# GNN layer kernel: second transpose of the far-window node pipeline moved from PE/PSUM to a DRAM round trip with VectorE block transposes, plus pool and gather-split adjustments

A Trainium2 kernel in Tile, reviewed for correctness before it was run.

## The reference

~~~python
import numpy as np
import jax
import jax.numpy as jnp
def _softmax(x, axis=-1):
    return jax.nn.softmax(x, axis=axis)
def _gelu(x):
    return jax.nn.gelu(x, approximate=True)
def _silu(x):
    return jax.nn.silu(x)
def _sigmoid(x):
    return jax.nn.sigmoid(x)
def _layernorm(x, axis=-1, eps=1e-05):
    m = jnp.mean(x, axis=axis, keepdims=True)
    v = jnp.var(x, axis=axis, keepdims=True)
    return (x - m) / jnp.sqrt(v + eps)
def _scatter_add(tgt, idx, src, axis=0):
    return tgt.at[idx].add(src)
def _segment_sum(src, seg, n):
    return jax.ops.segment_sum(src, seg, n)
kernel_name = 'mk_gnn_preln_d1_gnn_r8_3109e3'
def setup_inputs(seed: int=0):
    np.random.seed(seed)
    _w = jnp.asarray
    def _rec_inputs():
        import jax
        import jax.numpy as jnp
        _gk = jax.random.key(seed)
        x = -0.0003713 + 1 * jax.random.normal(jax.random.fold_in(_gk, 1), (6250, 256), jnp.float32)
        _s = jax.random.randint(jax.random.fold_in(_gk, 2), (100000,), 0, 6250, jnp.int32)
        _d = jax.random.randint(jax.random.fold_in(_gk, 3), (100000,), 0, 6250, jnp.int32)
        _loop = jnp.arange(6250, dtype=jnp.int32)
        src = jnp.concatenate([_s, _d, _loop])
        dst = jnp.concatenate([_d, _s, _loop])
        _o = jnp.argsort(dst, stable=True)
        src = src[_o]
        dst = dst[_o]
        edge_attr_65 = 0.000166551 + 1.00014 * jax.random.normal(jax.random.fold_in(_gk, 11), (206250, 65), jnp.float32)
        return (x, src, dst, edge_attr_65)
    x, src, dst, edge_attr_65 = _rec_inputs()
    def _L0_gnn_setup():
        import jax, jax.numpy as jnp
        import numpy as np
        N_NODES = 6250
        N_EDGES = 100000
        D = 256
        F_EDGE = 64
        LN_EPS = 1e-05
        key = jax.random.key(seed)
        ks = jax.random.split(key, 12)
        s = 0.05
        return {'x': jax.random.normal(ks[0], (N_NODES, D), jnp.float32), 'edge_index': jax.random.randint(ks[1], (2, N_EDGES), 0, N_NODES, jnp.int64), 'edge_attr': jax.random.normal(ks[2], (N_EDGES, F_EDGE + 1), jnp.float32), 'W_e1': jax.random.normal(ks[3], (D, F_EDGE), jnp.float32) * s, 'b_e1': jnp.zeros((D,), jnp.float32), 'W_e2': jax.random.normal(ks[4], (D, D), jnp.float32) * s, 'b_e2': jnp.zeros((D,), jnp.float32), 'W_le': jax.random.normal(ks[5], (D, D), jnp.float32) * s, 'b_le': jnp.zeros((D,), jnp.float32), 'W_g1': jax.random.normal(ks[6], (D, D), jnp.float32) * s, 'b_g1': jnp.zeros((D,), jnp.float32), 'ln_g': jnp.ones((D,), jnp.float32), 'ln_b': jnp.zeros((D,), jnp.float32), 'W_g2': jax.random.normal(ks[7], (D, D), jnp.float32) * s, 'b_g2': jnp.zeros((D,), jnp.float32)}
    _L0_gnn_all = _L0_gnn_setup()
    _L0_gnn_in = {k: v for k, v in _L0_gnn_all.items() if k in ('W_e1', 'b_e1', 'W_e2', 'b_e2', 'W_le', 'b_le', 'W_g1', 'b_g1', 'ln_g', 'ln_b', 'W_g2', 'b_g2')}
    del _L0_gnn_all
    return {'x': x, 'src': src, 'dst': dst, 'edge_attr_65': edge_attr_65, 'L0_gnn_W_e1': _L0_gnn_in['W_e1'], 'L0_gnn_b_e1': _L0_gnn_in['b_e1'], 'L0_gnn_W_e2': _L0_gnn_in['W_e2'], 'L0_gnn_b_e2': _L0_gnn_in['b_e2'], 'L0_gnn_W_le': _L0_gnn_in['W_le'], 'L0_gnn_b_le': _L0_gnn_in['b_le'], 'L0_gnn_W_g1': _L0_gnn_in['W_g1'], 'L0_gnn_b_g1': _L0_gnn_in['b_g1'], 'L0_gnn_ln_g': _L0_gnn_in['ln_g'], 'L0_gnn_ln_b': _L0_gnn_in['ln_b'], 'L0_gnn_W_g2': _L0_gnn_in['W_g2'], 'L0_gnn_b_g2': _L0_gnn_in['b_g2']}
def reference(x, src, dst, edge_attr_65, L0_gnn_W_e1, L0_gnn_b_e1, L0_gnn_W_e2, L0_gnn_b_e2, L0_gnn_W_le, L0_gnn_b_le, L0_gnn_W_g1, L0_gnn_b_g1, L0_gnn_ln_g, L0_gnn_ln_b, L0_gnn_W_g2, L0_gnn_b_g2):
    import jax
    import jax.numpy as jnp
    def _L0_gnn_ref(x, edge_index, edge_attr, W_e1, b_e1, W_e2, b_e2, W_le, b_le, W_g1, b_g1, ln_g, ln_b, W_g2, b_g2):
        import jax, jax.numpy as jnp
        import numpy as np
        N_NODES = 6250
        N_EDGES = 100000
        D = 256
        F_EDGE = 64
        LN_EPS = 1e-05
        polarity = jnp.clip(edge_attr[:, 0:1], 0.0, 1.0)
        raw = edge_attr[:, 1:]
        e = jax.nn.relu(raw @ W_e1.T + b_e1) @ W_e2.T + b_e2
        gated = e * (polarity + 0.01)
        edge_emb = gated @ W_le.T + b_le
        src, dst = (edge_index[0], edge_index[1])
        msg = jax.nn.relu(x[src] + edge_emb)
        aggr = jax.ops.segment_sum(msg, dst, num_segments=x.shape[0])
        h = (x + aggr) @ W_g1.T + b_g1
        mu = jnp.mean(h, axis=-1, keepdims=True)
        var = jnp.mean(jnp.square(h - mu), axis=-1, keepdims=True)
        hn = (h - mu) * jax.lax.rsqrt(var + LN_EPS) * ln_g + ln_b
        return jax.nn.relu(hn) @ W_g2.T + b_g2
    edge_index = jnp.stack([src, dst])
    h = jnp.maximum(_layernorm(x, axis=-1), 0.0)
    x = x + _L0_gnn_ref(h, edge_index, edge_attr_65, L0_gnn_W_e1, L0_gnn_b_e1, L0_gnn_W_e2, L0_gnn_b_e2, L0_gnn_W_le, L0_gnn_b_le, L0_gnn_W_g1, L0_gnn_b_g1, L0_gnn_ln_g, L0_gnn_ln_b, L0_gnn_W_g2, L0_gnn_b_g2)
    return x
_drawn_inputs = setup_inputs
def setup_inputs(seed=0):
    import zlib
    import numpy as np
    out = dict(_drawn_inputs(seed))
    spreads = {'L0_gnn_b_e1': (0.0, 2.0),
     'L0_gnn_b_e2': (0.0, 0.445),
     'L0_gnn_b_le': (0.0, 0.1),
     'L0_gnn_b_g1': (0.0, 2.0),
     'L0_gnn_ln_g': (1.0, 0.2),
     'L0_gnn_ln_b': (0.0, 0.1),
     'L0_gnn_b_g2': (0.0, 0.1)}
    factors = {'edge_attr_65': 4.079, 'L0_gnn_W_e1': 4.893}
    for name, (base, spread) in spreads.items():
        noise = np.random.default_rng([zlib.crc32(name.encode()), seed]).standard_normal(out[name].shape)
        drawn = base * np.exp(spread * noise) if base else spread * noise
        out[name] = jnp.asarray(drawn.astype(out[name].dtype))
    for name, factor in factors.items():
        out[name] = (out[name] * factor).astype(out[name].dtype)
    return out
~~~

## The kernel before

This version passed the check below.

Parts that the change does not touch are left out, as marked.

~~~python
from collections import deque
from contextlib import ExitStack
import concourse.bass as bass
import concourse.tile as tile
from concourse import mybir
from concourse.masks import make_identity, make_lower_triangular
from concourse._compat import with_exitstack
F32 = mybir.dt.float32
I32 = mybir.dt.int32
AF = mybir.ActivationFunctionType
ALU = mybir.AluOpType
AX = mybir.AxisListType
PSUM = bass.MemoryType.PSUM
DRAM = bass.MemoryType.DRAM
P = 128
N = 6250
D = 256
F = 64
E = 206250
EPS = 1e-5
NW = -(-N // P)
S = 4
L = 6
W = 32
GE = S * L * P
NF = E // GE
NB = NF * L + 1
NT = NB * S
NG = NF + 1
NP = -(-NB // 2)
FAR = NG - 2
MARGIN = 768
DEG = E // N
LEAD = 22
BANKS = 8
RAW = 10
HG = 15 + RAW
GU = 2 * L
KEPT = 2 * GU
EVERY = 5 * GU
ROWS = 4
BY_ROW = 5
SEEDS = 3
FILL = 3
APART = 6
FEW = KEPT // 4
QUIET = (GU - 1, 0)
GATES = {0: (-1, 3), 2: (-1, 5), 4: (-1, 6), 6: (-1, 8), 8: (-1, 9), 10: (-1, 10), 12: (-1, 12), 14: (-1, 15), 16: (-1, 17), 18: (-1, 18), 20: (0, 1), 22: (0, 2)}
RING = L
CH = 4
AHEAD = 10
CLEAR = 4
# ... lines 53 to 72 left out
def spread_out(p):
    m = p - p % 16
    return [(a, b) for a, b in ((0, m), (m, p)) if a < b]
def rows(ap, t, p, n):
    return ap[t * P:t * P + p * n, :].rearrange("(t p) d -> p t d", p=p)
@with_exitstack
def gnn_kernel(ctx: ExitStack, tc: tile.TileContext, x, src_c, src_r, dst_c, dst_r, pol_c, raw_t, w_e1t, w_e2,
               w_let, w_g1t, w_g2t, vec_c, row_v, x_t, out):
    nc = tc.nc
    const = ctx.enter_context(tc.tile_pool(name="const", bufs=1))
    dram = ctx.enter_context(tc.tile_pool(name="dram", bufs=1, space=DRAM))
    hb_d = dram.tile([N, D], F32, name="hb_d")
    st_d = dram.tile([NW, 2, P], F32, name="st_d")
    sum_d = dram.tile([N + W, 2, D], F32, name="sum_d")
    zero_d = dram.tile([P, 2, D], F32, name="zero_d")
    def load(name, shape, src, eng):
        t = const.tile(shape, src.dtype, name=name)
        eng.dma_start(out=t, in_=src)
        return t
    def vec(w_t):
        return w_t.rearrange("(c p) n -> p c n", p=P)
    ident = const.tile([P, P], F32, name="ident")
    eps_t = const.tile([P, 1], F32, name="eps_t")
    zero_c = const.tile([P, 1], F32, name="zero_c")
    we1_s = const.tile([P, D], F32, name="we1_s")
    wc_s = const.tile([P, 2, D], F32, name="wc_s")
    bc_s = const.tile([P, 2, D], F32, name="bc_s")
    src_s = const.tile([P, NT], I32, name="src_s")
    pol_s = const.tile([P, NT], F32, name="pol_s")
    rel = const.tile([P, NT], F32, name="rel")
    base_b = const.tile([P, NG, S], F32, name="base_b")
    rowid = const.tile([P, NG], F32, name="rowid")
    rs_s = const.tile([P, NW], F32, name="rs_s")
    nm_s = const.tile([P, NW], F32, name="nm_s")
    iota_w = const.tile([P, W], F32, name="iota_w")
    iota_p = const.tile([P, P], F32, name="iota_p")
    mid = const.tile([P, NG], F32, name="mid")
    ones = const.tile([P, P], F32, name="ones")
    bad_i = const.tile([1, 1], I32, name="bad_i")
    def behind(ins, other):
        if other is not None:
            tc.add_manual_dep(ins.ins, other.ins.name, mybir.DependencyInfo(
                mybir.DependencyClass.Sync, mybir.DependencyReason.DATA), reason="one wait for several")
    def apart_from(ins, *others):
        for other in others:
            if other is not None:
                tc.declare_no_dep(ins.ins, other.ins, reason="what is waited for has waited for it")
    def row_stats(pool, p, t, row_of, mv=None):
        if mv is None:
            mv = pool.tile([P, t, 2], F32, name=f"mv{t}")
        for i in range(t):
            st = pool.tile([P, 6], F32, name="st")
# ... lines 125 to 130 left out
    def finish_nodes(nd, ps, w, n):
        r = w * P
        def turn(a, pool=nd, name="aT"):
# ... lines 134 to 137 left out
            aT = pool.tile([P, 2, P], F32, name=name)
            if n == P:
                ps.read(nc.scalar.activation(aT, pt[:, 0, :].rearrange("p (c n) -> p c n", c=2), AF.Copy))
            else:
                for c in range(2):
                    nc.scalar.activation(aT[:, c, :n], pt[:, 0, c * P:c * P + n], AF.Copy)
            return aT
        def first(aT, bias_by_pe=False):
            ph = ps()
            if bias_by_pe:
                nc.tensor.matmul(ph[:n, 0, :], ones[0:1, :n], bg1_b[0:1], start=True, stop=False)
            for c in range(2):
                z = nc.tensor.matmul(ph[:n, 0, :], aT[:, c, :n], wg1_s[:, c, :], start=c == 0 and not bias_by_pe,
                                     stop=c == 1)
            ps.wrote(z)
            hs = nd.tile([P, D], F32, name="hs")
            if bias_by_pe:
                hb = ph[:, 0, :]
            else:
                hb = hs
                ps.read(nc.vector.tensor_add(hs[:n], ph[:n, 0, :], bg1_b[:n]))
            return hs, hb, row_stats(nd, n, 1, lambda i: hb[:n])
        def root(hs):
            hs, hb, mv = hs
            rs = nd.tile([P, 1], F32, name="rs1")
            nc.scalar.activation(rs[:n], mv[:n, :, 1], AF.Sqrt, bias=eps_t[:n])
            return hs, hb, mv, rs
        def scaled(hs):
            hs, hb, mv, rs = hs
            nc.vector.reciprocal(rs[:n], rs[:n])
            nc.vector.tensor_scalar(hs[:n], hb[:n], mv[:n, 0, 0:1], rs[:n], op0=ALU.subtract, op1=ALU.mult)
            return hs
        def second(hs):
            pt = ps()
            for c in range(2):
                z = nc.tensor.transpose(pt[:, 0, c * P:c * P + n], hs[:n, c * P:(c + 1) * P], ident[:n, :n])
            ps.wrote(z)
            nT = nd.tile([P, 2, P], F32, name="nT")
            for c in range(2):
                a = nc.scalar.activation(nT[:, c, :n], pt[:, 0, c * P:c * P + n], AF.Relu, bias=lnb_s[:, c:c + 1],
                                         scale=lng_s[:, c:c + 1])
            ps.read(a)
            return nT, a
        def third(nT, xt):
            nT, a = nT
            po = ps()
            for c in range(2):
                z = nc.tensor.matmul(po[:n, 0, :], nT[:, c, :n], wg2_s[:, c, :], start=c == 0, stop=c == 1)
                if c == 0:
                    behind(z, a)
            ps.wrote(z)
            ot = nd.tile([P, D], F32, name="ot")
            ps.read(nc.vector.tensor_add(ot[:n], po[:n, 0, :], xt[:n]))
            for i, (a, b) in enumerate(spread_out(n)):
                eng = nc.scalar if i else nc.sync
                eng.dma_start(out=out[bass.ds(r + a, b - a), :], in_=ot[a:b])
        def load_x():
            xt = nd.tile([P, D], F32, name="xt3")
            for a, b in spread_out(n):
                nc.sync.dma_start(out=xt[a:b], in_=x[bass.ds(r + a, b - a), :])
            return xt
        def offset(xt):
            nc.vector.scalar_tensor_tensor(xt[:n], xt[:n], zero_c[:n], bg2_b[:n], op0=ALU.add, op1=ALU.add)
        return turn, first, root, scaled, second, third, load_x, offset
    NU = 2 * NB
    fast = ExitStack()
    fast.enter_context(tc.manual_schedule())
    with fast:
        big = ExitStack()
        ld = big.enter_context(tc.tile_pool(name="ld", bufs=2))
        sel_p = big.enter_context(tc.tile_pool(name="sel", bufs=1))
        e1_p = big.enter_context(tc.tile_pool(name="e1", bufs=1))
        msg_p = big.enter_context(tc.tile_pool(name="msg", bufs=1))
        hx_p = big.enter_context(tc.tile_pool(name="hx", bufs=1))
        psz = big.enter_context(tc.tile_pool(name="psz", bufs=1, space=PSUM))
        raw, fours, sel, e1, hg, msg, ms = {}, {}, {}, {}, {}, {}, {}
        features = [e1_p.tile([P, 2, 512], F32, name=f"e1{i}") for i in range(RING)]
        evictions = {}
        places = [hx_p.tile([P, 2, D], F32, name=f"hx{i}") for i in range(RAW)]
        kept = [msg_p.tile([P, 2, D], F32, name=f"msg{i}") for i in range(KEPT)]
        select_in = [sel_p.tile([P, L * S, W], F32, name=f"sel{i}") for i in range(2)]
        users, formerly = {}, {}
        class Bank:
            def __init__(self, tile):
                self.tile, self.held, self.whole, self.last = tile, False, False, 0
                self.reader = self.writer = None
        class Banks:
            def __init__(self):
                self.all = [Bank(psz.tile([P, 2, D], F32, name=f"pz{i}")) for i in range(BANKS)]
                self.uses = 0
                self.any = False
            def take(self, whole, of=None):
                free = [b for b in self.all if not b.held and (of is None or b.whole == of)]
                if not free:
                    return None
                bank = min(free, key=lambda b: b.last)
                self.touch(bank)
                bank.whole = whole
# ... lines 236 to 239 left out
            def __call__(self):
                self.now = None if self.any else self.take(False, False)
                self.now = self.now or self.take(False)
                self.now.reader = self.now.writer = None
# ... lines 244 to 250 left out
        def load_pair(q):
# ... lines 252 to 254 left out
            if k == 0:
                fours[t] = ld.tile([P, 2, 512], F32, name="raw")
# ... lines 257 to 344 left out
        def turn_of(u):
# ... lines 346 to 351 left out
            elif u < NF * GU - GU:
                if u % GU == GU - 1:
                    for i in range(1, 1 + L // 2):
                        first_layer(q + i)
                    load_until((q + 1 + L // 2) // 2 + 1)
                    sums(True)
            elif u % 4 == 1:
                if u == NU - 9:
                    first_layer(NP - 1)
                if u > NU - 10:
                    sums(False)
        def forward(u, between=lambda: None):
            edge_part(u)
            between()
# ... lines 366 to 371 left out
        for _ in range(9):
            nc.tensor.matmul(ps()[:, 0, :P], ones, ones, start=True, stop=True)
        make_identity(nc, ident)
        warm = const.tile([P, 1], F32, name="warm")
        nc.scalar.activation(warm, eps_t, AF.Sqrt, bias=eps_t)
        nc.scalar.dma_start(out=we1_s, in_=w_e1t)
        src_0 = const.tile([P, 2 * RAW], I32, name="src_0")
        mv_0 = const.tile([P, 2 * RAW, 2], F32, name="mv_0")
        rs_0 = const.tile([P, 2 * RAW], F32, name="rs_0")
        nm_0 = const.tile([P, 2 * RAW], F32, name="nm_0")
        nc.scalar.dma_start(out=src_0, in_=src_c[:, :2 * RAW])
        vecs = load("vecs", [P, 8], vec_c, nc.scalar)
        be1_s, be2_s, lng_s, lnb_s = (vecs[:, 2 * i:2 * i + 2] for i in range(4))
        load_pair(0)
        early = ExitStack()
        w0 = early.enter_context(tc.tile_pool(name="w0", bufs=1))
        wle_s = w0.tile([P, 2, D], F32, name="wle_s")
        nc.sync.dma_start(out=wle_s, in_=vec(w_let))
        we2_s = w0.tile([P, 2, D], F32, name="we2_s")
        nc.scalar.dma_start(out=we2_s, in_=vec(w_e2))
        nc.gpsimd.iota(iota_w, pattern=[[1, W]], base=0, channel_multiplier=0, allow_small_or_imprecise_dtypes=True)
        nc.gpsimd.iota(iota_p, pattern=[[1, P]], base=0, channel_multiplier=0, allow_small_or_imprecise_dtypes=True)
        nc.gpsimd.iota(mid, pattern=[[GE, NG]], base=GE // 2, channel_multiplier=0, allow_small_or_imprecise_dtypes=True)
        p32 = const.tile([P, 1], F32, name="p32")
        for j in range(S):
            nc.gpsimd.iota(p32[j * W:(j + 1) * W], pattern=[[0, 1]], base=0, channel_multiplier=1,
                           allow_small_or_imprecise_dtypes=True)
        raw_rows = iter((u, i) for u in range(RAW) for i in range(2))
        def rows_of_x(n):
# ... lines 401 to 403 left out
                nc.gpsimd.indirect_dma_start(
                    out=hg[u][:, i, :], out_offset=None, in_=x,
                    in_offset=bass.IndirectOffsetOnAxis(ap=src_0[:, 2 * u + i:2 * u + i + 1], axis=0))
        rows_of_x(8)
        full = NF * L * S
        dst_f = w0.tile([P, NT], F32, name="dst_f")
        be2_b = w0.tile([P, 2, P], F32, name="be2_b")
        with tc.tile_pool(name="p1", bufs=4) as p1, tc.tile_pool(name="p1x", bufs=11) as p1x:
            parts = list(chunks())
            xts, mvs = {}, {}
            units = iter(range(LEAD))
            def load_rows(k, halves=1):
                if k < len(parts):
                    t0, p, t = parts[k]
                    xts[k] = p1x.tile([P, CH, D], F32, name="xt")
                    h = t // halves
                    for i in range(halves):
                        for a, b in spread_out(p):
                            nc.sync.dma_start(out=xts[k][a:b, i * h:(i + 1) * h], in_=rows(x, t0 + i * h, p, h)[a:b])
            def stats(k, i0, i1):
                t0, p, t = parts[k]
                if i0 == 0:
                    mvs[k] = p1.tile([P, CH, 2], F32, name="mvx")
                for i in range(i0, min(i1, t)):
                    row_stats(p1, p, 1, lambda _: xts[k][:p, i, :], mvs[k][:, i:i + 1, :])
            def root(k):
                t0, p, t = parts[k]
                nc.scalar.activation(rs_s[:p, t0:t0 + t], mvs[k][:p, :t, 1], AF.Sqrt, bias=eps_t[:p])
            def nodes_out(k):
                t0, p, t = parts[k]
# ... lines 434 to 437 left out
                for i in range(t):
                    nc.scalar.activation(xt[:p, i, :], xt[:p, i, :], AF.Relu, bias=nm_s[:p, t0 + i:t0 + i + 1],
                                         scale=rs_s[:p, t0 + i:t0 + i + 1])
                hb = p1.tile([P, CH, D], F32, name="hb")
                for i in range(t):
                    nc.gpsimd.tensor_add(hb[:p, i, :], xt[:p, i, :], ble_b[:p])
                for a, b in spread_out(p):
                    nc.sync.dma_start(out=rows(hb_d, t0, p, t)[a:b], in_=hb[a:b, :t])
            def product():
                for k in range(2):
                    pw = ps()
                    for j in range(2):
                        nc.tensor.matmul(pw[:, 0, :], we2_s[:, j, k * P:(k + 1) * P], wle_s[:, j, :], start=j == 0,
                                         stop=j == 1)
                    if k:
                        nc.scalar.activation(wc_s[:, k, :], pw[:, 0, :], AF.Copy)
                    else:
                        nc.vector.tensor_copy(wc_s[:, k, :], pw[:, 0, :])
            def offset():
                pw = ps()
                for i in range(2):
# ... lines 459 to 463 left out
            rows_b = const.tile([P, 3, D], F32, name="rows_b")
# ... lines 465 to 476 left out
            lists = {3: (src_s, src_c), 9: (dst_f.bitcast(I32), dst_c), 11: (pol_s, pol_c)}
            for k in range(len(parts) + 1):
                last = len(parts) - 1
                if k < last - 1:
                    stats(k, 0, 2)
                if k == last:
                    stats(k, 0, CH)
                    root(k)
                if k == 0:
                    for j in range(2):
                        nc.vector.tensor_copy(be2_b[:, j, :], be2_s[:, j:j + 1].to_broadcast([P, P]))
                    product()
                if 0 < k <= last:
# ... lines 490 to 496 left out
                if k < last:
                    stats(k, 2 if k < last - 1 else 0, CH)
                    root(k)
                if k == 0:
                    first_layer(1)
                    offset()
                for _ in range((k > 0) + (k > 2 and k % 3 > 0)):
                    u = next(units, None)
# ... lines 505 to 507 left out
                    t, src = lists[k]
                    nc.scalar.dma_start(out=t, in_=src[:, :NT])
            for u in units:
                forward(u)
            nc.vector.tensor_scalar(pol_s, pol_s, 0.0, 1.0, op0=ALU.max, op1=ALU.min)
            nc.vector.tensor_scalar_add(pol_s, pol_s, 0.01)
        wg1_s = const.tile([P, 2, D], F32, name="wg1_s")
        wg2_s = const.tile([P, 2, D], F32, name="wg2_s")
        def node_weights():
            nc.sync.dma_start(out=wg1_s, in_=vec(w_g1t))
            nc.sync.dma_start(out=wg2_s, in_=vec(w_g2t))
        def first_rows():
            pb = ps().rearrange("p a b -> p (a b)")[:, :NG * S].rearrange("p (g j) -> p g j", j=S)
            nc.tensor.matmul(pb[:, :NF, :], ones[0:1, :],
                             dst_f[0:1, :full].rearrange("o (g r) -> o g r", r=L * S)[:, :, :S], start=True, stop=True)
            nc.tensor.matmul(pb[:, NF, :], ones[0:1, :], dst_f[0:1, full:], start=True, stop=True)
            nc.scalar.activation(base_b, pb, AF.Copy)
        def rows_of_edges():
# ... lines 526 to 530 left out
        def stats_out():
# ... lines 532 to 534 left out
            st_s = w0.tile([NW, 2, P], F32, name="st_s")
            nc.scalar.activation(st_s, pt[:NW, :, :P], AF.Copy)
            nc.sync.dma_start(out=st_d, in_=st_s)
        def row_numbers():
            for j in range(S):
# ... lines 540 to 543 left out
            for i in range(2):
                nc.sync.dma_start(out=zero_d[:, i, :], in_=zrow)
        far = w0.tile([P, 2, NG], F32, name="far")
        ends = w0.tile([P, 4], F32, name="ends")
        bad = w0.tile([P, 4], F32, name="bad")
        bad4 = w0.tile([4, 1], F32, name="bad4")
        apart = w0.tile([P, FAR * S], F32, name="apart")
# ... lines 551 to 573 left out
        def count():
            pq = ps()
            nc.tensor.matmul(pq[:4, 0, 0:1], bad, ones[:, 0:1], start=True, stop=True)
            nc.vector.tensor_copy(bad4, pq[:4, 0, 0:1])
        def total():
            pq = ps()
            nc.tensor.matmul(pq[:1, 0, 0:1], bad4, ones[0:4, 0:1], start=True, stop=True)
            nc.vector.tensor_copy(bad_i, pq[:1, 0, 0:1])
        with tc.tile_pool(name="hg", bufs=1) as hg_p, tc.tile_pool(name="ms", bufs=4) as ms_p, \
                tc.tile_pool(name="sel2", bufs=6) as sel2_p, tc.tile_pool(name="ab", bufs=2) as ab_p, \
                tc.tile_pool(name="nh", bufs=2) as nh, tc.tile_pool(name="nd", bufs=3) as nd, \
                tc.tile_pool(name="nk", bufs=1) as nk:
            base_i = nk.tile([1, NG * S], I32, name="base_i")
            zrow = nk.tile([P, D], F32, name="zrow")
            free = deque((hg_p.tile([P, 2, D], F32, name=f"hg{i}"), ()) for i in range(RAW, HG))
            fetched = RAW
            order = list(range(KEPT, NU))
            beside = {}
            for n, r in enumerate(range(RAW + BY_ROW, KEPT)):
                i = KEPT + EVERY * n + EVERY // 2
                beside[i] = r
# ... lines 595 to 599 left out
            summed = KEPT // 4
            second_half = False
            def gathers():
                nonlocal second_half
                while order:
# ... lines 605 to 622 left out
                    if not second_half:
                        order.popleft()
            single = deque((r, i) for r in range(RAW, RAW + BY_ROW) for i in range(2))
            listed = {}
            at_row = 0
            def numbers(k):
                if k < len(single) and single[k] not in listed:
                    r, i = single[k]
                    listed[r, i] = nk.tile([1, P], I32, name=f"list{i}")
# ... lines 632 to 741 left out
            def keep(g):
                if g is not None:
                    ms[g] = ms_p.tile([P, D], F32, name="ms")
# ... lines 745 to 750 left out
                    for w in range(NW):
                        if groups_of(w)[0] == g + CLEAR and g >= KEPT // (2 * L):
                            soon(6, lambda w=w: clear(w))
                        if w in left and g in left[w]:
                            left[w].remove(g)
                            if not left[w]:
                                if g < KEPT // GU:
                                    spare = Spare(kept[GU * w:GU * (w + 1)])
                                    soon(7, lambda w=w, spare=spare: far_work(w, spare, spare, spare))
                                elif w in held_back:
                                    i = held_back.index(w) * KEPT // FILL
                                    spare = Spare(kept[i:i + KEPT // FILL])
                                    far_work(w, spare, spare, spare, True)
                                else:
                                    far_work(w)
                        elif groups_of(w)[-1] == g:
                            late.pop(w)()
                        elif groups_of(w)[-1] == g + 1 == FAR:
                            late[w] = node_work(w)
            def add_pairs(last=False):
                nonlocal summed
                whole_groups = []
                pairs = 0
                while summed + pairs < NP and min(4 * (summed + pairs) + 4, NU) < made + last:
                    pairs += 1
                for g in ready:
                    for b in blocks_of(g):
                        whole_groups.append(add_up(b))
                    keep(g)
                    whole_groups.pop()
                ready.clear()
                for _ in range(pairs):
                    newest = done.get(4 * summed + 3, ())
                    for b in (2 * summed, 2 * summed + 1):
                        if b < NB:
                            whole_groups.append(add_up(b, newest))
                            newest = ()
                            if b % L == 0 and group_of(b) + 1 < NG:
# ... lines 789 to 792 left out
            todo = {}
            now = 0
            late = {}
            steps = deque()
            rest = deque()
            whole_units = {}
            ready, fillers = [], []
            left = {w: set(groups_of(w)) for w in range(NW) if groups_of(w)[-1] < FAR}
            held_back = sorted(left)[-FILL:]
            ending = {-2: [], -1: []}
            moves = {}
            firsts = {}
            def soon(n, fn):
                moves.setdefault(now + n, []).append(fn)
            def clear(w):
                if groups_of(w)[-1] < FAR:
                    wide = "(q r) i d -> q (r i d)"
                    nc.sync.dma_start(out=sum_d[w * P:(w + 1) * P].rearrange(wide, q=16),
                                      in_=zero_d.rearrange(wide, q=16))
            def rows_out(g, k):
# ... lines 813 to 816 left out
                for i in range(2):
                    j = 2 * k + i
                    nc.sync.dma_start(out=sum_d[bass.ds(firsts[g][j], W), i, :], in_=ms[g][j * W:(j + 1) * W, :])
            class Spare:
                def __init__(self, tiles):
                    self.tiles, self.halves = list(tiles), []
                def tile(self, shape, dtype, name):
# ... lines 824 to 826 left out
                    if n > D:
                        t = self.tiles.pop().rearrange("p a b -> p (a b)")
                    else:
                        if not self.halves:
                            t = self.tiles.pop()
                            self.halves = [t[:, 1, :], t[:, 0, :]]
                        t = self.halves.pop()
                    t = t[:, :n]
                    return t.rearrange("p (a b) -> p a b", a=shape[1]) if len(shape) == 3 else t
            def far_work(w, nd=nd, nh=nh, ab_p=ab_p, filling=False):
                box = {}
                turn, first, root, scaled, second, third, load_x, offset = finish_nodes(nd, ps, w, P)
                def h_of_x():
                    box["xt"] = load_x()
                    box["h"] = nh.tile([P, 2, P], F32, name="stb").rearrange("p a b -> p (a b)")
                def load():
                    nc.scalar.activation(box["h"], box["xt"], AF.Relu, bias=nm_s[:, w:w + 1], scale=rs_s[:, w:w + 1])
                    box["ab"] = ab_p.tile([P, 2, D], F32, name="ab")
                    nc.sync.dma_start(out=box["ab"], in_=sum_d[w * P:(w + 1) * P])
                def add(i):
                    nc.vector.tensor_add(box["h"], box["h"], box["ab"][:, i, :])
                def turned():
                    at_last(box)
                    box["hT"] = turn(box["h"], nh, "hT")
                def one():
                    box["hs"] = first(box["hT"])
                def rooted():
                    box["hs"] = root(box["hs"])
                def normed():
                    box["hs"] = scaled(box["hs"])
                def two():
                    box["nT"] = second(box["hs"])
                def three():
                    third(box["nT"], box["xt"])
                stages = [turned, one, rooted, normed, two, three]
                def run(i):
                    stages[i]()
                    if i < len(stages) - (3 if filling else 1):
                        at(now + (2, 1, 1, 2, 3)[i], lambda: run(i + 1))
                soon(1, h_of_x)
                soon(4, load)
                steps.extend((now + 9 + i, lambda i=i: add(i), box) for i in range(2))
                steps.append((now + 10, lambda: offset(box["xt"]), box))
                if filling:
                    fillers.append(stages[-2:])
                at(now + 12, lambda: run(0))
            def at_last(box):
                for s in [s for s in steps if s[2] is box]:
                    steps.remove(s)
                    s[1]()
            def at(u, fn):
                todo.setdefault(max(u, now), deque()).append(fn)
            def node_work(w, spread_now=False):
                n = min(P, N - w * P)
                gs = groups_of(w)
                box = {}
                far_apart = (3, 5, 4) if gs[-1] < NG - 3 else (2, 3, 2)
                turn, first, root, scaled, second, third, load_x, offset = finish_nodes(nd, ps, w, n)
                def spread():
                    box["xt"] = load_x()
                    box["hT"] = nh.tile([P, 2, P], F32, name="hT")
                    nc.sync.dma_start(out=box["hT"][:, :, :n], in_=x_t[:, :, w * P:w * P + n])
                    st = nh.tile([P, 2, P], F32, name="stb")
                    nc.sync.dma_start(out=st, in_=st_d[w:w + 1].to_broadcast([P, 2, P]))
                    box["st"] = st
                    box["sel2"] = []
                    for g in gs:
                        s2 = sel2_p.tile([P, P], F32, name="s2")
                        nc.vector.tensor_scalar(s2, iota_p, rowid[:, g:g + 1], float(-w * P), op0=ALU.subtract,
                                                op1=ALU.is_equal)
                        box["sel2"].append(s2)
                    steps.extend((now + 3, lambda i=i, c=c: ready(i, c), box) for i in range(2) for c in range(2))
                    steps.append((now + 3, lambda: offset(box["xt"]), box))
                def ready(i, c):
                    hT, st = box["hT"], box["st"]
                    nc.vector.scalar_tensor_tensor(hT[:, c, :n], hT[:, c, :n], zero_c, st[:, i, :n], op0=ALU.add,
                                                   op1=(ALU.mult, ALU.add)[i])
                def sums_of(part):
                    for c in range(2):
                        if part[0] == gs[0]:
                            box["pa", c] = ps()[:, 0, :n]
                            box["bank", c] = ps.now
                            ps.now.held = True
                        for g in part:
                            nc.tensor.matmul(box["pa", c], ms[g][:, c * P:(c + 1) * P],
                                             box["sel2"][gs.index(g)][:, :n], start=g == gs[0], stop=g == gs[-1])
                def halves_out():
                    at_last(box)
                    hT = box["hT"]
                    for c in range(2):
                        nc.vector.scalar_tensor_tensor(hT[:, c, :n], hT[:, c, :n], 0.0, box["pa", c], op0=ALU.max,
                                                       op1=ALU.add)
                        box["bank", c].held = False
                def rows_of():
                    at_last(box)
# ... lines 922 to 929 left out
                    if gs[-1] < NG - 2:
                        at(now + far_apart[0], one)
                def one():
                    box["hs"] = first(box["hT"], gs[-1] == NG - 1)
                    if gs[-1] < NG - 2:
                        normed()
                    if gs[-1] < NG - 2:
                        at(now + far_apart[1], two)
                def normed():
                    box["hs"] = scaled(root(box["hs"]))
                def two():
                    box["nT"] = second(box["hs"])
                    if gs[-1] < NG - 2:
                        at(now + far_apart[2], three)
                def three():
                    third(box["nT"], box["xt"])
                if spread_now:
# ... lines 947 to 1059 left out
def any_order(tc, dram, v):
    nc = tc.nc
    acc_d = dram.tile([N + P, D], F32, name="acc_d")
# ... lines 1063 to 1065 left out
    T = 2 * S
    with tc.tile_pool(name="sc", bufs=1) as sc, tc.tile_pool(name="sk", bufs=2) as sk, \
            tc.tile_pool(name="sp1", bufs=1, space=PSUM) as sp1, tc.tile_pool(name="sp2", bufs=2, space=PSUM) as sp2:
        tri = sc.tile([P, P], F32, name="tri")
        make_lower_triangular(nc, tri, 1.0, diag=True)
        spare = sc.tile([P, 1], F32, name="spare")
        nc.gpsimd.iota(spare, pattern=[[0, 1]], base=N, channel_multiplier=1, allow_small_or_imprecise_dtypes=True)
        zero = sc.tile([P, D], F32, name="zero")
# ... lines 1074 to 1076 left out
        def start(w, n):
            xt = sk.tile([P, D], F32, name="x_a")
            nc.sync.dma_start(out=xt[:n], in_=x[bass.ds(w * P, n), :])
            mv = v["row_stats"](sk, n, 1, lambda i: xt[:n])
            rs = sk.tile([P, 1], F32, name="rs_a")
# ... lines 1082 to 1088 left out
        def pair(t, k):
            q = t * 2 + k
            raw = sk.tile([P, 512], F32, name="raw_a")
            nc.sync.dma_start(out=raw, in_=raw_t[bass.ds(t, 1), :, k, :].rearrange("o p n -> p (o n)"))
            src = sk.tile([P, T], I32, name="src_a")
            nc.sync.dma_start(out=src, in_=src_c[:, bass.ds(q * T, T)])
            pol = sk.tile([P, T], F32, name="pol_a")
# ... lines 1096 to 1098 left out
            dst_i = sk.tile([P, T], I32, name="dst_a")
            nc.sync.dma_start(out=dst_i, in_=dst_c[:, bass.ds(q * T, T)])
            dst = sk.tile([P, T], F32, name="dstf_a")
            nc.vector.tensor_copy(dst, dst_i)
            dms = sk.tile([P, T], F32, name="dms_a")
            nc.vector.tensor_scalar(dms, dst, spare, None, op0=ALU.subtract)
            row_i = sk.tile([P, T * P], I32, name="row_a")
            nc.sync.dma_start(out=row_i, in_=dst_r[bass.ds(q, 1), :].to_broadcast([P, T * P]))
            row = sk.tile([P, T * P], F32, name="rowf_a")
            nc.vector.tensor_copy(row, row_i)
            e1 = sk.tile([P, 2, 2, 512], F32, name="e1_a")
            for s in range(2):
                for c in range(2):
                    pe = sp1.tile([P, 512], F32, name="pe_a")
                    nc.tensor.matmul(pe, we1_s[s * F:(s + 1) * F, c * P:(c + 1) * P], raw[s * F:(s + 1) * F, :],
                                     start=True, stop=True)
                    nc.scalar.activation(e1[:, s, c, :], pe, AF.Relu, bias=be1_s[:, c:c + 1])
            for t in range(T):
                s, k = divmod(t, S)
                hg = sk.tile([P, D], F32, name="hg_a")
                nc.gpsimd.indirect_dma_start(out=hg, out_offset=None, in_=hb_d,
                                             in_offset=bass.IndirectOffsetOnAxis(ap=src[:, t:t + 1], axis=0))
                same = sk.tile([P, P], F32, name="same_a")
                cnt = sk.tile([P, 1], F32, name="cnt_a")
                nc.vector.scalar_tensor_tensor(same, row[:, t * P:(t + 1) * P], dst[:, t:t + 1], tri,
                                               op0=ALU.is_equal, op1=ALU.mult, accum_out=cnt)
                to = sk.tile([P, 1], F32, name="to_a")
                nc.vector.scalar_tensor_tensor(to, cnt, 1.0, dms[:, t:t + 1], op0=ALU.is_equal, op1=ALU.mult)
                idx = sk.tile([P, 1], I32, name="idx_a")
                nc.vector.tensor_scalar(idx, to, spare, None, op0=ALU.add)
                pz = sp2.tile([P, D], F32, name="pz_a")
                for c in range(2):
                    nc.tensor.matmul(pz, e1[:, s, c, k * P:(k + 1) * P], wc_s[:, c, :], start=c == 0, stop=c == 1)
                z = sk.tile([P, D], F32, name="z_a")
                nc.vector.tensor_add(z, pz, bc_s[:, 0, :])
                nc.vector.scalar_tensor_tensor(z, z, pol[:, t:t + 1], hg, op0=ALU.mult, op1=ALU.add)
                nc.scalar.activation(z, z, AF.Relu)
                pd = sp2.tile([P, D], F32, name="pd_a")
                nc.tensor.matmul(pd, same, z, start=True, stop=True)
                m = sk.tile([P, D], F32, name="m_a")
                nc.scalar.activation(m, pd, AF.Copy)
                nc.gpsimd.indirect_dma_start(out=acc_d, out_offset=bass.IndirectOffsetOnAxis(ap=idx, axis=0),
                                             in_=m, in_offset=None, compute_op=ALU.add)
        with tc.For_i(0, NP // 2, 1) as t:
            pair(t, 0)
            pair(t, 1)
        class Fresh:
            def __call__(self):
                return sp1.tile([P, 1, D], F32, name="ps_a")
            def read(self, ins):
                pass
            wrote = read
        def nodes(w, n):
            ac = sk.tile([P, D], F32, name="ac_a")
            nc.sync.dma_start(out=ac[:n], in_=acc_d[bass.ds(w * P, n), :])
            turn, one, root, scaled, two, three, load_x, offset = v["finish_nodes"](sk, Fresh(), w, n)
            xt = load_x()
            offset(xt)
            three(two(scaled(root(one(turn(ac))))), xt)
        with tc.For_i(0, full, 1) as w:
            nodes(w, P)
        nodes(full, N - full * P)
def kernel(x, src, dst, edge_attr_65, L0_gnn_W_e1, L0_gnn_b_e1, L0_gnn_W_e2, L0_gnn_b_e2, L0_gnn_W_le, L0_gnn_b_le,
           L0_gnn_W_g1, L0_gnn_b_g1, L0_gnn_ln_g, L0_gnn_ln_b, L0_gnn_W_g2, L0_gnn_b_g2):
    import numpy as np
    import concourse.bacc as bacc
    from concourse.bass_utils import run_bass_kernel_spmd
    def laid(a):
# ... lines 1167 to 1186 left out
    ins = {
# ... lines 1188 to 1194 left out
        "w_e1t": laid(np.tile(np.asarray(L0_gnn_W_e1).T, (2, 1))),
# ... lines 1196 to 1205 left out
    args = [nc.dram_tensor(k, a.shape, mybir.dt.from_np(a.dtype), kind="ExternalInput").ap()
            for k, a in arrays.items()]
    args.append(nc.dram_tensor("out_0_dram", (N, D), F32, kind="ExternalOutput").ap())
# ... lines 1209 to 1213 left out
~~~

## The change

For windows finished during the main loop, the normalised node rows `hs` are no longer transposed on TensorE through a PSUM bank. They are written to one of eight DRAM tiles, read back with 32x32 blocks rearranged, transposed block by block on VectorE, and given the layernorm affine and relu in place on ScalarE. This takes work off PE and the PSUM banks. The head-only weights move to a pool that closes early, making room for the new `pm` tiles, and one fewer kept unit is gathered row by row.

~~~diff
--- before.py
+++ after.py
@@ -38,9 +38,9 @@
 GU = 2 * L
 KEPT = 2 * GU
 EVERY = 5 * GU
 ROWS = 4
-BY_ROW = 5
+BY_ROW = 4
 SEEDS = 3
 FILL = 3
 APART = 6
 FEW = KEPT // 4
@@ -84,8 +84,9 @@
     hb_d = dram.tile([N, D], F32, name="hb_d")
     st_d = dram.tile([NW, 2, P], F32, name="st_d")
     sum_d = dram.tile([N + W, 2, D], F32, name="sum_d")
     zero_d = dram.tile([P, 2, D], F32, name="zero_d")
+    turn_d = [dram.tile([P, D], F32, name=f"turn_d{i}") for i in range(8)]
     def load(name, shape, src, eng):
         t = const.tile(shape, src.dtype, name=name)
         eng.dma_start(out=t, in_=src)
         return t
@@ -177,8 +178,13 @@
                 a = nc.scalar.activation(nT[:, c, :n], pt[:, 0, c * P:c * P + n], AF.Relu, bias=lnb_s[:, c:c + 1],
                                          scale=lng_s[:, c:c + 1])
             ps.read(a)
             return nT, a
+        def relu_of(nT):
+            for c in range(2):
+                a = nc.scalar.activation(nT[:, c, :], nT[:, c, :], AF.Relu, bias=lnb_s[:, c:c + 1],
+                                         scale=lng_s[:, c:c + 1])
+            return nT, a
         def third(nT, xt):
             nT, a = nT
             po = ps()
             for c in range(2):
@@ -197,9 +203,9 @@
                 nc.sync.dma_start(out=xt[a:b], in_=x[bass.ds(r + a, b - a), :])
             return xt
         def offset(xt):
             nc.vector.scalar_tensor_tensor(xt[:n], xt[:n], zero_c[:n], bg2_b[:n], op0=ALU.add, op1=ALU.add)
-        return turn, first, root, scaled, second, third, load_x, offset
+        return turn, first, root, scaled, second, relu_of, third, load_x, offset
     NU = 2 * NB
     fast = ExitStack()
     fast.enter_context(tc.manual_schedule())
     with fast:
@@ -384,11 +390,13 @@
         be1_s, be2_s, lng_s, lnb_s = (vecs[:, 2 * i:2 * i + 2] for i in range(4))
         load_pair(0)
         early = ExitStack()
         w0 = early.enter_context(tc.tile_pool(name="w0", bufs=1))
-        wle_s = w0.tile([P, 2, D], F32, name="wle_s")
+        head = ExitStack()
+        h0 = head.enter_context(tc.tile_pool(name="h0", bufs=1))
+        wle_s = h0.tile([P, 2, D], F32, name="wle_s")
         nc.sync.dma_start(out=wle_s, in_=vec(w_let))
-        we2_s = w0.tile([P, 2, D], F32, name="we2_s")
+        we2_s = h0.tile([P, 2, D], F32, name="we2_s")
         nc.scalar.dma_start(out=we2_s, in_=vec(w_e2))
         nc.gpsimd.iota(iota_w, pattern=[[1, W]], base=0, channel_multiplier=0, allow_small_or_imprecise_dtypes=True)
         nc.gpsimd.iota(iota_p, pattern=[[1, P]], base=0, channel_multiplier=0, allow_small_or_imprecise_dtypes=True)
         nc.gpsimd.iota(mid, pattern=[[GE, NG]], base=GE // 2, channel_multiplier=0, allow_small_or_imprecise_dtypes=True)
@@ -406,9 +414,9 @@
                     in_offset=bass.IndirectOffsetOnAxis(ap=src_0[:, 2 * u + i:2 * u + i + 1], axis=0))
         rows_of_x(8)
         full = NF * L * S
         dst_f = w0.tile([P, NT], F32, name="dst_f")
-        be2_b = w0.tile([P, 2, P], F32, name="be2_b")
+        be2_b = h0.tile([P, 2, P], F32, name="be2_b")
         with tc.tile_pool(name="p1", bufs=4) as p1, tc.tile_pool(name="p1x", bufs=11) as p1x:
             parts = list(chunks())
             xts, mvs = {}, {}
             units = iter(range(LEAD))
@@ -510,8 +518,9 @@
             for u in units:
                 forward(u)
             nc.vector.tensor_scalar(pol_s, pol_s, 0.0, 1.0, op0=ALU.max, op1=ALU.min)
             nc.vector.tensor_scalar_add(pol_s, pol_s, 0.01)
+        head.close()
         wg1_s = const.tile([P, 2, D], F32, name="wg1_s")
         wg2_s = const.tile([P, 2, D], F32, name="wg2_s")
         def node_weights():
             nc.sync.dma_start(out=wg1_s, in_=vec(w_g1t))
@@ -581,9 +590,9 @@
             nc.vector.tensor_copy(bad_i, pq[:1, 0, 0:1])
         with tc.tile_pool(name="hg", bufs=1) as hg_p, tc.tile_pool(name="ms", bufs=4) as ms_p, \
                 tc.tile_pool(name="sel2", bufs=6) as sel2_p, tc.tile_pool(name="ab", bufs=2) as ab_p, \
                 tc.tile_pool(name="nh", bufs=2) as nh, tc.tile_pool(name="nd", bufs=3) as nd, \
-                tc.tile_pool(name="nk", bufs=1) as nk:
+                tc.tile_pool(name="nk", bufs=1) as nk, tc.tile_pool(name="pm", bufs=2) as pm:
             base_i = nk.tile([1, NG * S], I32, name="base_i")
             zrow = nk.tile([P, D], F32, name="zrow")
             free = deque((hg_p.tile([P, 2, D], F32, name=f"hg{i}"), ()) for i in range(RAW, HG))
             fetched = RAW
@@ -795,9 +804,9 @@
             late = {}
             steps = deque()
             rest = deque()
             whole_units = {}
-            ready, fillers = [], []
+            ready, fillers, turned_rows = [], [], []
             left = {w: set(groups_of(w)) for w in range(NW) if groups_of(w)[-1] < FAR}
             held_back = sorted(left)[-FILL:]
             ending = {-2: [], -1: []}
             moves = {}
@@ -834,9 +843,9 @@
                     t = t[:, :n]
                     return t.rearrange("p (a b) -> p a b", a=shape[1]) if len(shape) == 3 else t
             def far_work(w, nd=nd, nh=nh, ab_p=ab_p, filling=False):
                 box = {}
-                turn, first, root, scaled, second, third, load_x, offset = finish_nodes(nd, ps, w, P)
+                turn, first, root, scaled, second, relu_of, third, load_x, offset = finish_nodes(nd, ps, w, P)
                 def h_of_x():
                     box["xt"] = load_x()
                     box["h"] = nh.tile([P, 2, P], F32, name="stb").rearrange("p a b -> p (a b)")
                 def load():
@@ -844,8 +853,22 @@
                     box["ab"] = ab_p.tile([P, 2, D], F32, name="ab")
                     nc.sync.dma_start(out=box["ab"], in_=sum_d[w * P:(w + 1) * P])
                 def add(i):
                     nc.vector.tensor_add(box["h"], box["h"], box["ab"][:, i, :])
+                def out_rows(a):
+                    box["d"] = turn_d[len(turned_rows) % len(turn_d)]
+                    turned_rows.append(w)
+                    nc.sync.dma_start(out=box["d"], in_=a)
+                def in_blocks():
+                    box["pm"] = pm.tile([P, 2 * S, W], F32, name="pm")
+                    rows = box["d"].rearrange("(b i) (c a j) -> a i c b j", i=W, a=S, j=W)
+                    for q in range(S):
+                        nc.sync.dma_start(out=box["pm"][q * W:(q + 1) * W].rearrange("i (c b) j -> i c b j", c=2),
+                                          in_=rows[q])
+                def blocks_turned(name, pool):
+                    t = pool.tile([P, 2, P], F32, name=name)
+                    nc.vector.transpose(t.rearrange("p c n -> p (c n)"), box["pm"].rearrange("p q j -> p (q j)"))
+                    return t
                 def turned():
                     at_last(box)
                     box["hT"] = turn(box["h"], nh, "hT")
                 def one():
@@ -853,23 +876,33 @@
                 def rooted():
                     box["hs"] = root(box["hs"])
                 def normed():
                     box["hs"] = scaled(box["hs"])
+                def second_out():
+                    out_rows(box["hs"])
+                def second_turned():
+                    box["nT"] = relu_of(blocks_turned("nT", nd))
                 def two():
                     box["nT"] = second(box["hs"])
                 def three():
                     third(box["nT"], box["xt"])
-                stages = [turned, one, rooted, normed, two, three]
+                line = [(turned, 2, False), (one, 1, False), (rooted, 1, False), (normed, 1, False),
+                        (second_out, 2, True), (in_blocks, 3, True), (second_turned, 2, False), (three, 0, False)]
+                if filling:
+                    line = line[:4]
                 def run(i):
-                    stages[i]()
-                    if i < len(stages) - (3 if filling else 1):
-                        at(now + (2, 1, 1, 2, 3)[i], lambda: run(i + 1))
+                    line[i][0]()
+                    if i < len(line) - 1:
+                        if line[i + 1][2]:
+                            soon(line[i][1], lambda: run(i + 1))
+                        else:
+                            at(now + line[i][1], lambda: run(i + 1))
                 soon(1, h_of_x)
                 soon(4, load)
                 steps.extend((now + 9 + i, lambda i=i: add(i), box) for i in range(2))
                 steps.append((now + 10, lambda: offset(box["xt"]), box))
                 if filling:
-                    fillers.append(stages[-2:])
+                    fillers.append((two, three))
                 at(now + 12, lambda: run(0))
             def at_last(box):
                 for s in [s for s in steps if s[2] is box]:
                     steps.remove(s)
@@ -880,9 +913,9 @@
                 n = min(P, N - w * P)
                 gs = groups_of(w)
                 box = {}
                 far_apart = (3, 5, 4) if gs[-1] < NG - 3 else (2, 3, 2)
-                turn, first, root, scaled, second, third, load_x, offset = finish_nodes(nd, ps, w, n)
+                turn, first, root, scaled, second, _, third, load_x, offset = finish_nodes(nd, ps, w, n)
                 def spread():
                     box["xt"] = load_x()
                     box["hT"] = nh.tile([P, 2, P], F32, name="hT")
                     nc.sync.dma_start(out=box["hT"][:, :, :n], in_=x_t[:, :, w * P:w * P + n])
@@ -1150,9 +1183,9 @@
             wrote = read
         def nodes(w, n):
             ac = sk.tile([P, D], F32, name="ac_a")
             nc.sync.dma_start(out=ac[:n], in_=acc_d[bass.ds(w * P, n), :])
-            turn, one, root, scaled, two, three, load_x, offset = v["finish_nodes"](sk, Fresh(), w, n)
+            turn, one, root, scaled, two, _, three, load_x, offset = v["finish_nodes"](sk, Fresh(), w, n)
             xt = load_x()
             offset(xt)
             three(two(scaled(root(one(turn(ac))))), xt)
         with tc.For_i(0, full, 1) as w:
~~~

## The check

The check is the build for the chip, then a run in the instruction-level simulator with its race detector on. The run must end, and the outputs must be finite and agree with the reference within bounds. The ways it can end:

A. it passes
B. a data race: two accesses to the same memory (SBUF, PSUM or DRAM) that nothing orders, a PSUM bank conflict among them
C. a semaphore race: a wait that different increments can meet, or an increment or clear that is not ordered with a wait and can change what the wait sees
D. deadlock or hang: instructions wait on each other for ever, whether the build finds the cycle, the simulator stops, or the run times out
E. NaN or inf turns up in an output or on the way
F. wrong values: finite, but they differ from the reference by more than the check allows
G. a read of memory that was never written or still holds another tile's data, or an access out of bounds
H. the build refuses the kernel: no space, an operand or instruction that the hardware rules do not allow, or a check of the builder such as low-precision accumulation
I. the chip stops the program with an error

## The review, before the run

**Layout.** `in_blocks` reads `"(b i) (c a j) -> a i c b j"` with i=32, a=4, j=32, so b=4 and c=2.
- It gives pm[32q+i, 4c+b, j] = hs[32b+i, 128c+32q+j].
- The Trainium skill's VectorE page says this engine transposes independent 32x32 blocks. `nc.vector.transpose` therefore puts hs[32b+i, 128c+32q+j] at partition 32q+j, column 128c+32b+i.
- That is nT[f, c, n] = hs[n, 128c+f], the layout `second` produced.
- `relu_of` applies `lng_s[:, c:c + 1]` and `lnb_s[:, c:c + 1]` per feature as before. The in-place activation reads and writes the same elements.

**Coverage.** Four DMAs of 32 partitions x 8 x 32 fill all of `pm`. `out_rows` fills all of [128, 256], since far windows use n = P. Nothing unwritten is read.

**DRAM ordering.** `turn_d` consists of Tile-managed tiles, one name each. The write, the four reads and the rewrite eight windows later are tracked as RAW and WAR. Sharing the sync queue is not what orders them.

**SBUF.** `h0` holds wle_s 2 KiB, we2_s 2 KiB and be2_b 1 KiB per partition. `product()` and the head's `offset()` are its visible uses, and both belong to the head. `head.close()` follows p1/p1x closing, so pool nesting is kept. `pm` costs 2 x 1 KiB, so the main phase gains about 3 KiB.

**Spare tiles.** Windows 0 and 1 pass `spare` as nd, nh and ab_p. `blocks_turned("nT", nd)` takes the half that `second` took. `pm` comes from its own pool, so the count of halves is unchanged.

**Slots of `pm` (bufs=2).** A tile lives from `in_blocks` to `second_turned`, nominally 3 steps.
- Ordinary windows span about 4224 edges against 3072 per group, so at most one ends per group, at least 12 steps apart.
- Windows 0 and 1 both wait for group 1 and start together, which makes two tiles.
- With BY_ROW=4, unit 23's gather sits beside 24+60*9+30 = 594, mid-group. Before it was 534, the same phase modulo 12.
- The nearest ordinary window ends with group 49, near 600. The pair starts later, through `soon(7, ...)`, so a third `in_blocks`, that window's, should come about six steps before the pair's, and its transpose should have been emitted by then. The hidden servicing of `todo` could narrow this.

**Other slots.** xt3 now lives about 23 steps instead of 20. Starts 12 or more apart need two, or briefly three, of nd's three buffers. hs is held until its outgoing DMA ends, which still fits. The last ordinary window (43) starts near 735 and ends near 760 of 806 units, so no `soon` callback should be stranded at the end.

**PSUM and PE.** One bank use disappears per far window finished in the main loop. `third` still takes, writes and reads its own bank, and `behind(z, a)` names the second ScalarE relu, which follows the transpose. No new shared-bank accumulation appears.

**Control flow.** With `filling`, `line[:4]` runs turned, one, rooted, normed with delays 2, 1, 1, as before. `fillers` now holds tuples instead of list slices, which matters only if hidden code mutates them. All three visible callers unpack nine values.

**Gather split.** `range(RAW + BY_ROW, KEPT)` grows from 9 to 10 units. Index 594 is inside NU = 806, and the kept tiles are free well before the held-back windows reuse them near 755.

**Numerics.** The round trip and block transpose move fp32 values unchanged.

**Least trusted.** The DMA in `in_blocks` has a four-dimensional DRAM pattern (32, 2, 4, 32) that cannot be merged. Every other visible DMA needs three dimensions or fewer, so a builder limit there would refuse it. Both sides are given the same four-dimensional shape and the last dimension is contiguous with 128-byte runs. The helpers `out_rows(a)` and `blocks_turned(name, pool)` are more general than their single use, which suggests this path has been built before. The `pm` slot overlap comes second.

Chances: A 66%, B 4%, C 2%, D 8%, E 1%, F 4%, G 3%, H 11%, I 1%.

Forecast: A.

## The result

The version passed the check. It also gave the right result on a Trainium2 chip.

## Which parts matter

Each of these was run through the same check:

- the change without its part at lines 848 to 865 (from `def turned():`) of the kernel before: passed the check

## Why

The main result decides the outcome: the whole change passed the build and the race-detected simulation, and it was right on a Trainium2 chip. A second run left out the part from `def turned():`, which holds the new helpers, the `line` table and the new `run`. It also passed. That version still had `BY_ROW = 4`, the `h0` pool, the opened `pm` pool and `fillers.append((two, three))`. These therefore stand without the round trip, and only the full run speaks for the round trip itself.

**Order of the round trip.** `hs` goes to DRAM in `out_rows`, comes back in `in_blocks`, and is transposed in `second_turned`. Each stage is queued only after the previous one has been emitted, because `line[i][0]()` runs before `soon(...)` or `at(...)` registers `run(i + 1)`. The write to `box["d"]` is thus always earlier in code than its four reads, so the framework sees a read after a write and makes the reads wait. The Trainium skill's DMA page says that one queue does not order a DMA behind an earlier DMA whose bytes it reads, so this tracked wait is what holds. Separately timed stages could have been emitted in the wrong order under the two schedulers (not run).

**Reuse of `turn_d`.** `turn_d[len(turned_rows) % len(turn_d)]` returns to a buffer after eight windows. These are framework-managed tiles, so the rewrite is tracked against the old reads. The eight buffers also keep that wait far from the current work.

**Layout.** The view `"(b i) (c a j) -> a i c b j"` puts hs[32b+i, 128c+32q+j] at partition 32q+i, block 4c+b, column j. `nc.vector.transpose` transposes each 32x32 block, which leaves the value at partition 32q+j, column 128c+32b+i. That is the feature-major layout `third` multiplies by `wg2_s`. Exchanging `a` and `b` on the right of the arrow alone would keep all shapes and give finite wrong values (not run).

**Partition walk.** The destination is `box["pm"][q * W:(q + 1) * W]`, whose later dimensions stay inside one partition row. The loop over `q` does the move between partition groups. Each DMA has 32 x 8 runs of 128 bytes, and the build accepted the pattern of 32, 2, 4 and 32.

**Slots.** A `pm` tile lives from `in_blocks` to `second_turned`, nominally three steps, in a pool of two. In code order, a third `in_blocks` that came before the first holder's `second_turned` would wait on a release that stands later. The build found no such deadlock.

**Pool release.** `head.close()` comes after the block that owns `p1` and `p1x`, and every use of `wle_s`, `we2_s` and `be2_b` that is shown stands before it.

**Dependency in `third`.** `relu_of` returns the second activation, so `behind(z, a)` still makes the first matmul wait for both halves. Returning the first would weaken that hand-placed wait (not run).

The evidence does not settle how close `pm` or `nd` came to running out of slots, nor how much SBUF was spare. The code that services `moves` and `todo` is left out. No run isolates `BY_ROW` or `h0`.

## On a chip

The version gave the right result on a Trainium2 chip, so nothing is open on the values of that run. A simulator pass alone would leave the chip's timing open; the Trainium skill's DMA page reports stale reads on silicon when such DMAs lack a completion wait, and here the tracked wait supplies it. One correct chip run is not a proof for every timing.

## The review in hindsight

The forecast was right. The step that decided it was the index trace from `rows` through the 32x32 transposition to nT[f, c, n] = hs[n, 128c+f], together with the remark that tracked dependencies on `turn_d`, rather than the shared sync queue, order the round trip.

Two steps were weaker than they read. The worry about the four-dimensional DMA was met partly with the remark that the general helpers suggest "this path has been built before". That is a guess about history and closes nothing; only the successful build did. The review also said that the DRAM pattern "cannot be merged", but in a [128, 256] tile with rows back to back the step of `i` is 256 elements and that of `c` is 128 with a count of 2, so on the DRAM side alone these two fold into one dimension of 64. The `pm` estimate, with a third `in_blocks` "about six steps" before the pair, rests on nominal delays, and the review itself said that servicing of `todo` could narrow it.

The review also did not state what makes write-then-read the tracked direction: `run` registers the next stage only after the current one has been emitted. That line would have closed the ordering question more firmly than the mention of RAW and WAR alone.

## What to carry to other kernels

When an on-chip transpose is replaced by a trip through DRAM, trace one element's indices through the write, the rearranged read and the block transpose. The VectorE transposes only within 32x32 blocks, so the DMA must place the blocks. Check that the read is emitted after the write and waits for its completion, because a shared queue does not order the two. Keep partition movement in dimension 0 of each SBUF side, with separate DMAs where needed.
